# A change to a kernel

A Trainium2 kernel in raw Bass. Each change is traced through the code before it is run; then its result is given, and at the end why.

## The inputs

The reference program's inputs, by name, type and shape:

~~~text
x: float32 [4096, 256]
adj: int32 [4096, 4096]
L0_gnn_W_self: float32 [256, 256]
L0_gnn_b_self: float32 [256]
L0_gnn_W_nb: float32 [256, 256]
L0_gnn_b_nb: float32 [256]
L0_gnn_W_comb: float32 [512, 256]
L0_gnn_b_comb: float32 [256]
L0_ffn_Wg: float32 [256, 8]
L0_ffn_bg: float32 [8]
L0_ffn_W1: float32 [8, 256, 256]
L0_ffn_b1: float32 [8, 256]
L0_ffn_W2: float32 [8, 256, 256]
L0_ffn_b2: float32 [8, 256]
~~~

## The kernel

This version passes the check below. Parts that the changes do not touch are left out, as marked.

~~~python
import math
from contextlib import ExitStack
import concourse.bass as bass
from concourse import mybir
ALU = mybir.AluOpType
ACT = mybir.ActivationFunctionType
AX = mybir.AxisListType
F32 = mybir.dt.float32
F16 = mybir.dt.float16
F8 = mybir.dt.float8e4
BF16 = mybir.dt.bfloat16
I32 = mybir.dt.int32
U32 = mybir.dt.uint32
P = 128
Q = 32
G = P // Q
EPS = 1e-5
XS = 2.0 ** 11
def gnn_moe_kernel(nc, x, adj, W_self, b_self, W_nb, b_nb, W_comb, b_comb, Wg, bg, W1, b1, W2, b2, out):
    N, D = x.shape
    E, _, H = W1.shape
    NT = N // P
    B = 4
    NG = NT // B
    KT = D // P
    NQ = N // G
    TT = 2 * P
    CAP = N + TT
    ET = (2 * N + E * (TT - 1)) // TT
    EA = -(-(N - E * (TT - 1)) // TT)
    EB = ET - EA
    DUM = ET - 2 * N // TT
    ROWS = E * CAP + DUM * TT
    RW = D + 4
    TOK, EXP0, W0, DW = D, D + 1, D + 2, D + 3
    SEG = NG // 2 + 1
    RUNS = SEG * E
    def done_by(k):
        return (2 * B * P * (max(k, NG // 2 - 1) + 1) + E * (TT - 1)) // TT
    assert D == H == 2 * P and N % (G * P) == 0 and E == 8 and B == 4
    xs_dram = nc.dram_tensor("dispatched", (ROWS, RW), F32, kind="Internal").ap()
    yp_dram = nc.dram_tensor("pair_out", (2 * N, D), F32, kind="Internal").ap()
# ... lines 43 to 47 left out
    with ExitStack() as ctx:
        def sb(name, shape, dt):
            return ctx.enter_context(nc.sbuf_tensor(name, shape, dt))
        def sem(name):
            return ctx.enter_context(nc.semaphore(name))
        bank = [ctx.enter_context(nc.psum_tensor(f"bank{i}", [P, 512], F32)) for i in range(8)]
# ... lines 54 to 60 left out
        cbank = bank[1]
# ... lines 62 to 79 left out
        wg_f = sb("wg_f", [P, KT, E], F32)
# ... lines 81 to 83 left out
        bcol = sb("bcol", [P, 2, KT], F32)
# ... lines 85 to 88 left out
        ones = sb("ones", [P, P], F16)
# ... lines 90 to 134 left out
        NQT = N // TT
# ... lines 136 to 149 left out
        RY = 8
# ... lines 151 to 159 left out
        def cut_setup(n):
            cuts[0] += n
            assert cuts[0] <= 2 * E * KT * H
            return setup_mem[:, cuts[0] - n:cuts[0]]
        wraw = cut_setup(4 * KT * D).rearrange("p (w t n) -> p w t n", w=4, t=KT)
# ... lines 165 to 169 left out
        identf = cut_setup(P)
        bbig = cut_setup(2 * KT * P).rearrange("p (w t n) -> p w t n", w=2, t=KT)
        ZR = 8
        zT = cut_setup(ZR * 2 * KT * P).bitcast(F16).rearrange("p (r h q n) -> p r h q n", r=ZR, h=2, q=2 * KT)
        b2_bc = z_flat[:, :].bitcast(F32)[:, 0:E * H].rearrange("p (e n) -> p e n", e=E)
        ring = stage[:, :, :, :].rearrange("p a b c -> p (a b c)").bitcast(F32)
        def cut(n):
            cuts[1] += n
            assert cuts[1] <= 8 * NQ
            return ring[:, cuts[1] - n:cuts[1]]
        R = 8
# ... lines 181 to 189 left out
        Y = len(yin)
        late = z_lo[:, :, :].rearrange("p t n -> p (t n)").bitcast(F32)
        taken = [0]
        def cut_late(n):
            taken[0] += n
            assert taken[0] <= NT * D // 2
            return late[:, taken[0] - n:taken[0]]
# ... lines 197 to 203 left out
        passed = cut_late(2 * RUNS).rearrange("p (a r) -> p a r", a=2)
        col = cut_late(2)
        runi = cut_late(EB).bitcast(I32)
        diag = cut_late(EB).bitcast(F16).rearrange("p (a t) -> p a t", a=2)
        tabps = fold[0][:, 0:2 * EB]
        etp16 = [b_[:, :].bitcast(F16) for b_ in tps]
        mask32 = [mask[:, i].rearrange("p b j -> p (b j)").bitcast(U32).rearrange("p (b k w) -> p b k w", b=G, k=NG) for i in range(2)]
        maskT32 = [maskT[:, i].bitcast(U32).rearrange("p (k b w) -> p b k w", b=G, k=NG) for i in range(4)]
        maskT8 = [maskT[:, i].rearrange("p (k m e) -> p k m e", k=NG, e=B) for i in range(4)]
        s_w, s_small, s_bc, s_b12 = sem("weights_loaded"), sem("small_loaded"), sem("rows_of_biases_loaded"), sem("expert_biases_loaded")
        s_x = [sem("x0_loaded"), sem("x1_loaded"), sem("x2_loaded"), sem("x4_loaded"), sem("x6_loaded")]
        s_iot, s_b2 = sem("table_iotas"), sem("b2_loaded")
        s_io, s_cst, s_idt, s_pad = sem("iotas"), sem("constants"), sem("identity"), sem("pad_rows")
        s_wtp, s_wtc, s_fold, s_wfh, s_scw = (sem(n) for n in (
            "weights_transposed", "wT_copied", "weights_folded", "fold_hi", "fold_scales"))
        s_gi = sem("gather_indices")
        s_fmx, s_fmr, s_fch, s_wf, s_bb, s_cp, s_cb = (sem(n) for n in (
            "fold_max", "fold_max_sums", "fold_chain", "fold_split", "bias_spread", "const_product", "const_row"))
        s_st, s_ve, s_rs, s_nb = sem("stats_chain"), sem("variance"), sem("rstd"), sem("norm_scales")
        s_xhA, s_xhP, s_ztp, s_zth, s_ztl = (sem(n) for n in (
            "normalised_by_scalar", "normalised_by_pool", "z_transposed", "zT_hi", "zT_lo"))
        s_up, s_sp, s_uh, s_ul, s_self, s_sfc = (sem(n) for n in (
            "neighbour_product", "self_product", "neighbour_hi", "neighbour_lo", "self_copied", "self_and_const"))
        s_adj = [sem(f"adj_loaded{i}") for i in range(4)]
        s_mD, s_mA, s_T, s_mm = sem("mask_by_vector"), sem("mask_by_scalar"), sem("mask_transposed"), sem("neighbours_summed")
        s_dg, s_ts, s_x1, s_s2, s_ve2, s_rs2 = (sem(n) for n in (
            "degree_chain", "acc_read", "x1_made", "stats2_chain", "variance2", "rstd2"))
        s_xh2, s_hi2, s_lo2, s_tp2, s_xT2, s_lgp = (sem(n) for n in (
            "normalised2", "hi2", "lo2", "transposed2", "transposed2_copied", "logits_product"))
        s_lg = sem("logits")
        s_rc, s_both, s_sl, s_rkp, s_slot = (sem(n) for n in ("route_chain", "one_hots", "slot_chain", "ranks", "slots"))
        s_sc = [sem("first_half_dispatched"), sem("second_half_dispatched")]
        s_ew, s_emx, s_emr, s_ech, s_es, s_eh, s_el = (sem(n) for n in (
            "expert_weights_loaded", "expert_max", "expert_max_sums", "expert_chain", "expert_scales",
            "expert_hi", "expert_lo"))
        s_tch, s_tab, s_dum = (sem(n) for n in ("table_chain", "tables", "dummies_written"))
        s_padw, s_gap, s_pow, s_eb = sem("pads_written"), sem("logit_gaps"), sem("gap_powers"), sem("power_base")
        s_er = [sem(f"expert_rows_loaded{i}") for i in range(R)]
        s_etp, s_idc, s_exT, s_ehp, s_eg, s_ehi, s_elo, s_eyp, s_ey = (sem(n) for n in (
            "e_transposed", "e_numbers_copied", "e_transposed_copied", "e_hidden_product", "e_hidden", "e_hidden_hi", "e_hidden_lo",
            "e_out_product", "e_out"))
        s_ysc = [sem(f"outputs_scattered{i}") for i in range(RY)]
        s_padr, s_yh, s_tdg, s_tps = sem("pad_places"), sem("last_half_of_pairs_loaded"), sem("table_columns"), sem("table_spread")
        s_g2, s_gt = sem("gate_steps"), sem("outputs_weighted")
        s_yl, s_o1, s_o2, s_out = [sem(f"pairs_loaded{i}") for i in range(Y)], sem("first_added"), sem("second_added"), sem("out_written")
        class Chain:
            def __init__(self, eng, s, base):
                self.eng, self.s, self.base, self.n = eng, s, base, 0
            def __call__(self, ins):
                self.n += 1
                ins.then_inc(self.s, 1)
                self.eng.wait_ge(self.s, self.base + self.n)
        def flat(a, t):
            return a[:, at(t), :].rearrange("p o n -> p (o n)")
        def spread(a, n=B):
            return a[:, :].rearrange("p (o e) -> p o e", o=1).to_broadcast((P, n, E))
        def at(t, n=1):
            return slice(t, t + n) if isinstance(t, int) else bass.ds(t, n)
        def div(t, u, known, lag, n):
            return (known - lag) // n if known is not None else (unroll[0] // n) * kreg[0] + (u - lag) // n
        kreg, unroll = [None], [B]
        X1, NORM, LOGIT, SCORE, HOT, SLOT = 3, 4, 5, 6, 9, 11
        PT, PL, PR = 2, 3, 8
        EMAX, ESCALE, ESPLIT, PM = 3, 4, 5, 2
        GATE_STEPS = NT + SLOT - B + 1
        def steps(eng, step, peel, end, total=None, tail=0):
            run(eng, step, None, end)
        def run(eng, step, loops, end, n=B, done=0):
            for t in range(done, end):
                step(t, t, t)
        LAST_RANKS, EARLY_PE, EARLY_DVE = NT + PR - B, 1, 1
        TAB1 = EA
        def live(known, lag, total=None):
            total = NT if total is None else total
            return known is None or 0 <= known - lag < total
        def write_pad(eng, e):
            row = eng.value_load(padrow[0:1, e:e + 1], min_val=0, max_val=ROWS - TT)
            eng.dma_start(xs_dram[bass.ds(row, TT), :].rearrange("(p s) n -> p s n", s=2),
                          pad[:, :, :].to_broadcast((P, 2, RW))).then_inc(s_padw, 16)
        OWN, PAIRS, AHEAD = 2 * B, NT // 2, 5
        UNIT = 2.0 ** -19
        def z_row(t):
            return z_hi[:, at(t), 0:D].rearrange("p o d -> p (o d)")
        def pair(ps):
            return ps[:, :].rearrange("p (a d) -> p a d", a=2)
        def x_row(t):
            return rows_f[:, at(t), 0:D].rearrange("p o d -> p (o d)")
        MASKS, HELD = (0, 2, 5, 8, 11, 13), 4
        FIRST = len(MASKS)
        def load_experts(eng, held, lags, t, u, known):
            kept = {j: r for j, r in held.get("tiles", {}).items() if u > 0}
            held["tiles"] = {}
            for lag in lags:
                if live(known, lag, ET):
                    held[lag] = kept.get(u - lag)
                    if held[lag] is None:
                        held[lag] = eng.value_load(tab[0:1, 1, at(t - lag)], min_val=0, max_val=E - 1)
                    kept[u - lag] = held[lag]
            held["tiles"] = {j: r for j, r in kept.items() if j > u - max(lags)}
        XCUT = (0, 1, 2, 4, 6, NG)
        def load_x(eng, i, quadrants):
            a, b = XCUT[i:i + 2]
            for g in quadrants:
                eng.dma_start(x_sb[Q * g:Q * g + Q, B * a:B * b, :].rearrange("p (k e) d -> p k (e d)", e=B),
                              x_v[g, a:b].rearrange("k c n -> c k n")).then_inc(s_x[i], 16)
        def write_half(eng, h):
            eng.wait_ge(s_o2, NG + h)
            t = NT - B + h * B // 2
            for g in range(G):
                eng.dma_start(out_v[g, NG - 1, :, h * B // 2 * D:(h + 1) * B // 2 * D],
                              x_sb[Q * g:Q * g + Q, t:t + B // 2, :].rearrange("p e d -> p (e d)")).then_inc(s_out, 16)
        def apart(eng):
            eng.nop(nofuse=True)
        block = ctx.enter_context(nc.Block())
        @block.sync
        def _(sp):
            for w, m in enumerate((W_self, W_nb)):
                sp.dma_start(wraw[:, w], m.rearrange("(t p) n -> p t n", p=P)).then_inc(s_w, 16)
            for i in range(3):
                load_x(sp, i, (0, 1))
            sp.dma_start(wg_f[:, :, :], Wg.rearrange("(t p) n -> p t n", p=P)).then_inc(s_small, 16)
            for w, b_ in enumerate((b_self, b_nb)):
                sp.dma_start(bcol[:, w, :], b_.rearrange("(t p) -> p t", p=P), allow_slow_non_contiguous=True).then_inc(s_small, 16)
            for i in range(3, len(XCUT) - 1):
                load_x(sp, i, (0, 1))
            def load_adj(t):
                s = 2 * (t % 2)
                if t >= 2:
                    sp.wait_ge(s_mD, t - 1)
                for b in range(2):
                    for g in (0, 2, 1, 3):
                        sp.dma_start(stage[Q * g:Q * g + Q, s, b, :], adj_v[t // B, t % B, g, :, b, :]).then_inc(s_adj[s], 16)
            def load_expert(k):
                if k:
                    sp.wait_ge(s_el, 2 * k)
                for w, m in enumerate((W1, W2)):
                    sp.dma_start(wst[:, w], m[k].rearrange("(t p) n -> p t n", p=P)).then_inc(s_ew, 16)
            def write_dummy(i):
                q = E * CAP + i * TT
                sp.dma_start(xs_dram[q:q + TT, :].rearrange("(p s) n -> p s n", s=2),
                             pad[:, :, :].to_broadcast((P, 2, RW))).then_inc(s_dum, 16)
            for t in range(NT):
                load_adj(t)
                if t == 0:
                    sp.dma_start(const_bc[:, :], b_comb.rearrange("(o n) -> o n", o=1).to_broadcast((P, D))).then_inc(s_bc, 16)
                    sp.dma_start(bg_bc[:, :], bg.rearrange("(o n) -> o n", o=1).to_broadcast((P, E))).then_inc(s_bc, 16)
                if t % B == 3:
                    load_expert((t - 3) // B)
# ... lines 352 to 392 left out
            def write_out(k):
                sp.wait_ge(s_o2, k + 1)
                for g in range(G):
                    sp.dma_start(out_v[g, k], x_sb[Q * g:Q * g + Q, B * k:B * k + B, :].rearrange("p e d -> p (e d)")).then_inc(s_out, 16)
# ... lines 397 to 408 left out
        def _(pool):
# ... lines 410 to 416 left out
            gp.iota(tio[:, :], [[1, EA]], base=0, **small).then_inc(s_iot, 1)
            gp.iota(tileP[:, :], [[0, 1]], base=0, channel_multiplier=TT, allow_small_or_imprecise_dtypes=True).then_inc(s_iot, 1)
            gp.memset(ebase[:, :, :], math.e).then_inc(s_eb, 1)
            gp.iota(row32[:, :, TOK:TOK + 1], [[2 * B * P, NG], [2, B], [0, 1]], base=0, channel_multiplier=2 * B).then_inc(s_io, 1)
# ... lines 421 to 430 left out
            def rstd(k):
                pool.wait_ge(s_ve, k + 1)
                gp.tensor_tensor(rs[:, at(B * k, B)], ve[:, at(B * k, B)], mhalf[:, :], ALU.pow).then_inc(s_rs, 1)
                pool.wait_ge(s_rs, k + 1)
                gp.tensor_tensor(nbx[:, at(B * k, B)], mean[:, at(B * k, B)], rs[:, at(B * k, B)], ALU.mult).then_inc(s_nb, 1)
            def gather(t):
                s = 2 * (t % 2) + 1
                if t >= 2:
                    pool.wait_ge(s_mA, t - 1)
                for b in (2, 3):
                    gp.indirect_dma_start(
                        out=stage[:, s, b - 2, :], out_offset=None, in_=adj_q[:, :],
                        in_offset=bass.IndirectOffsetOnAxis(ap=gidx[:, 0:1], axis=0),
                        element_offset=(b * NQ + t // B * P + t % B) * N).then_inc(s_adj[s], 16)
            def dispatch(t):
                pool.wait_ge(s_lo2, t + 1)
                pool.wait_ge(s_hi2, t + 1)
                pool.wait_ge(s_slot, t // B + 1)
                for c in range(2):
                    gp.indirect_dma_start(
                        out=xs_dram[:, :], out_offset=bass.IndirectOffsetOnAxis(ap=slot[:, t, c:c + 1], axis=0),
                        in_=rows_f[:, t, :], in_offset=None).then_inc(s_sc[t // (NT // 2)], 16)
            def powers_of_e(k):
                if k == 0:
                    pool.wait_ge(s_eb, 1)
                pool.wait_ge(s_gap, k + 1)
                gp.tensor_tensor(egap[:, :, :], ebase[:, :, :], dgap[:, :, :], ALU.pow).then_inc(s_pow, 1)
            def normalise(t):
                gp.tensor_scalar(x_row(t), flat(x_sb, t), rs[:, at(t)], nbx[:, at(t)], ALU.mult, ALU.add).then_inc(s_xhP, 1)
            def self_and_const(k):
                if k == 0:
                    pool.wait_ge(s_cb, 1)
                pool.wait_ge(s_self, 2 * k + 2)
                gp.tensor_tensor(rows_f[:, at(B * k, B), 0:D], rows_f[:, at(B * k, B), 0:D],
                                 const_bc[:, :].rearrange("p (o d) -> p o d", o=1).to_broadcast((P, B, D)), ALU.add).then_inc(s_sfc, 1)
            for k in range(NG):
                rstd(k)
                if k == 1:
                    gather(0)
                if k >= OWN // B:
                    pool.wait_ge(s_nb, k + 1)
                    for t in range(B * k, B * k + B):
                        normalise(t)
                if k in (3, 5, 6):
                    gather((3, 5, 6).index(k) + 1)
            pool.dma_start(b1c[:, :, :], b1.rearrange("e (t p) -> p e t", p=P), allow_slow_non_contiguous=True).then_inc(s_b12, 16)
            self_and_const(0)
            self_and_const(1)
            gather(4)
            self_and_const(2)
            self_and_const(3)
            gather(5)
            self_and_const(4)
            self_and_const(5)
            gather(6)
            self_and_const(6)
            gather(7)
            self_and_const(7)
            LAST_POWERS = NT + X1
            sent = 0
            for s in range(GATE_STEPS + 1):
                if s > HOT and s % B == (HOT + 1) % B and (s - HOT) // B < NG - 1:
                    powers_of_e((s - HOT) // B)
                if s == LAST_POWERS:
                    powers_of_e(NG - 1)
                if 0 <= s - X1 < NT:
                    t = s - X1
                    pool.wait_ge(s_ve2, t + 1)
                    gp.tensor_tensor(rs[:, t:t + 1], ve[:, t:t + 1], mhalf[:, 0:1], ALU.pow).then_inc(s_rs2, 1)
                if PL + 2 <= s < NT:
                    pool.wait_ge(s_lgp, s - PL - 1)
                if FIRST <= s < NT - 2:
                    gather(s + 2)
                for _ in range(1 if s < NT - 2 else 2):
                    if sent < B * ((s - SLOT + (s == LAST_POWERS - 1)) // B + 1):
                        dispatch(sent)
                        sent += 1
            def scatter(t):
                a = t % RY
                pool.wait_ge(s_idc, t + 1)
                pool.wait_ge(s_gt, t + 1)
                for s in range(2):
                    gp.indirect_dma_start(
                        out=yp_dram[:, :], out_offset=bass.IndirectOffsetOnAxis(ap=enum[:, a, s:s + 1], axis=0),
                        in_=ysb[:, a, s, :], in_offset=None, bounds_check=2 * N - 1, oob_is_err=False).then_inc(s_ysc[a], 16)
# ... lines 516 to 518 left out
        def _(act):
            sc = nc.scalar
            act.dma_start(wraw[:, 2:4].rearrange("p w t n -> p (w t) n"),
                          W_comb.rearrange("(t p) n -> p t n", p=P)).then_inc(s_w, 16)
            for i in range(len(XCUT) - 1):
                load_x(act, i, (2, 3))
            act.wait_ge(s_cst, 1)
            sc.activation(unused[:, :], m100[:, :], ACT.Sigmoid)
            def masks(t, u, known):
                s = 2 * (u % 2) + 1
                act.wait_ge(s_adj[s], 32 * (div(t, u, known, 0, 2) + 1))
                if known is None or known >= 2:
                    act.wait_ge(s_T, t - 1)
                apart(act)
                sc.activation(mask[:, u % 2, 2:4, :], stage[:, s], ACT.Sigmoid, bias=m100[:, 0:1], scale=200.0,
                              saturate=False).then_inc(s_mA, 1)
            def normalise(k):
                act.wait_ge(s_nb, k + 1)
                for t in range(B * k, B * k + B):
                    sc.activation(x_row(t), flat(x_sb, t), ACT.Identity, bias=nbx[:, at(t)], scale=rs[:, at(t)]).then_inc(s_xhA, 1)
            def zt_hi(i):
                act.wait_ge(s_ztp, i + 1)
                if i >= ZR:
                    act.wait_ge(s_sp, i - ZR + 1)
                sc.copy(zT[:, i % ZR, 0].rearrange("p q n -> p (q n)"), zps[i % 3][:, :]).then_inc(s_zth, 1)
# ... lines 544 to 546 left out
            for k in range(OWN // B):
                normalise(k)
            for i in range(AHEAD - 1):
                zt_hi(i)
            act.wait_ge(s_scw, 2)
            for w in range(KT):
                sc.activation(wf[:, 0, w, :], fold[w][:, :], ACT.Copy, scale=scw[:, 0:1]).then_inc(s_wfh, 1)
            zt_hi(AHEAD - 1)
            for i in range(PAIRS):
                act.wait_ge(s_up, i + 1)
                sc.activation(z_hi[:, at(2 * i, 2), 0:D], pair(ups[i % 2]), ACT.Copy, scale=UNIT).then_inc(s_uh, 1)
                act.wait_ge(s_sp, i + 1)
                sc.activation(rows_f[:, at(2 * i, 2), 0:D], pair(sps[i % 2]), ACT.Copy, scale=scw[:, 2:3]).then_inc(s_self, 1)
                if i + AHEAD < PAIRS:
                    zt_hi(i + AHEAD)
                if i in MASKS:
                    t = MASKS.index(i)
                    masks(t, t, t)
            def main_step(t, u, known):
                if live(known, LOGIT):
                    act.wait_ge(s_tp2, t - LOGIT + 1)
                    if known is None or known - LOGIT >= 1:
                        act.wait_ge(s_lgp, t - LOGIT)
                    apart(act)
                    sc.copy(xT[:, :], tp2[:, :]).then_inc(s_xT2, 1)
                if live(known, NORM):
                    act.wait_ge(s_xh2, t - NORM + 1)
                    apart(act)
                    sc.copy(row16[:, at(t - NORM), 0:D].rearrange("p o d -> p (o d)"), xh[:, (u - NORM) % 2, :]).then_inc(s_hi2, 1)
                if live(known, 0) and known >= FIRST:
                    masks(t, u, known)
                if u % B == ESPLIT % B and live(known, ESPLIT):
                    expert_hi(div(t, u, known, ESPLIT, B))
            def expert_hi(k):
                act.wait_ge(s_es, k + 1)
                for w in range(2):
                    sc.activation(w12[:, at(k), w, 0].rearrange("p o t n -> p (o t n)"), wst[:, w].rearrange("p t n -> p (t n)"),
                                  ACT.Copy, scale=s12[:, w:w + 1]).then_inc(s_eh, 1)
            steps(act, main_step, 3, NT + LOGIT, tail=1)
            sc.activation(unused[:, :], m100[:, :], ACT.Gelu)
            def gate_rows(j):
                a = j % RY
                act.wait_ge(s_ey, j + 1)
                act.wait_ge(s_idc, j + 1)
                apart(act)
                for s in range(2):
                    last = sc.activation(ysb[:, a, s, :], ysb[:, a, s, :], ACT.Copy, scale=gate[:, a, s:s + 1])
                last.then_inc(s_gt, 1)
# ... lines 595 to 611 left out
            GATED = 2
            act.wait_ge(s_tab, 2)
            act.wait_ge(s_b12, 16)
            steps(act, expert_step, 2, ET, ET)
            for t in range(ET - GATED, ET):
# ... lines 617 to 619 left out
        def _(dve):
# ... lines 621 to 633 left out
            def powers(ch, out_, inv, mx):
                ch(v.tensor_scalar(mx, mx, 1e-30, None, ALU.max))
                ch(v.tensor_scalar(out_.bitcast(U32), mx.bitcast(U32), 0x7F800000, None, ALU.bitwise_and))
                ch(v.reciprocal(inv, out_))
            dve.wait_ge(s_io, 5)
            v.tensor_scalar(identf[:, :], diff[:, :], 0.0, None, ALU.is_equal).then_inc(s_idt, 1)
            v.tensor_scalar(ident[:, :], diff[:, :], 0.0, None, ALU.is_equal).then_inc(s_idt, 1)
            v.tensor_scalar(upper[:, :], diff[:, :], 0.0, None, ALU.is_gt).then_inc(s_idt, 1)
            v.memset(ones[:, :], 1.0).then_inc(s_idt, 1)
            v.memset(m100[:, :], -100.0).then_inc(s_cst, 1)
            v.memset(onesE[:, :], 1.0).then_inc(s_cst, 1)
# ... lines 645 to 649 left out
            v.memset(cmin[:, 0:1], 0.0).then_inc(s_cst, 1)
            def stats(k):
                if k in XCUT:
                    dve.wait_ge(s_x[XCUT.index(k)], 16 * G)
                stats_a(k)
            def masks(t, u, known):
                s = 2 * (u % 2)
                if known is None or known >= 2:
                    dve.wait_ge(s_T, t - 1)
                dve.wait_ge(s_adj[s], 128 * (div(t, u, known, 0, 2) + 1))
                apart(dve)
                v.tensor_scalar(mask[:, u % 2, 0:2, :], stage[:, s], 0.0, None, ALU.is_gt, saturate=False).then_inc(s_mD, 1)
            def mask_transpose(t, u, known):
                dve.wait_ge(s_mD, t + 1)
                dve.wait_ge(s_mA, t + 1)
                if known is None or known >= 4:
                    dve.wait_ge(s_mm, t - 3)
                v.transpose(maskT32[u % 4], mask32[u % 2]).then_inc(s_T, 1)
            def zt_lo(i):
                dve.wait_ge(s_zth, i + 1)
                v.tensor_tensor(zT[:, i % ZR, 1].rearrange("p q n -> p (q n)"), zps[i % 3][:, :],
                                zT[:, i % ZR, 0].rearrange("p q n -> p (q n)"), ALU.subtract).then_inc(s_ztl, 1)
            def fold_max(t):
                dve.wait_ge(s_fold, t + 1)
                v.tensor_reduce(fmx[:, 2 * t:2 * t + 1], fold[t][:, :], AX.X, ALU.max, apply_absolute_value=True).then_inc(s_fmx, 1)
            stats(0)
            stats(1)
            stats(2)
            dve.wait_ge(s_small, 16 * 3)
            dve.wait_ge(s_idt, 4)
            v.tensor_reduce(fmx[:, 1:2], wg_f[:, :, :].rearrange("p t n -> p (t n)"), AX.X, ALU.max, apply_absolute_value=True).then_inc(s_fmx, 1)
            for w in range(2):
                for t in range(KT):
                    v.tensor_scalar(bbig[:, w, t, :], ones[:, :], bcol[:, w, t:t + 1], None, ALU.mult).then_inc(s_bb, 1)
            fold_max(0)
            stats(3)
            fold_max(1)
            zt_lo(0)
            zt_lo(1)
            dve.wait_ge(s_fmr, 1)
            ch = Chain(dve, s_fch, 0)
            ch(v.tensor_copy(fmr[:, :], fms))
            ch(v.tensor_tensor(fmr[:, 0:1], fmr[:, 0:1], fmr[:, 2:3], ALU.max))
            powers(ch, fp2[:, :], fin[:, :], fmr[:, 0:2])
            v.tensor_scalar(scw[:, 0:2], fin[:, :], 2.0 ** 14, None, ALU.mult).then_inc(s_scw, 1)
            v.tensor_scalar(scw[:, 2:4], fp2[:, :], 2.0 ** -14 / XS, None, ALU.mult).then_inc(s_scw, 1)
            v.tensor_scalar(scw[:, 4:5], fin[:, 0:1], 2.0 ** 14 * XS * UNIT, None, ALU.mult).then_inc(s_scw, 1)
            dve.wait_ge(s_scw, 3)
            v.tensor_scalar(wg_s[:, 0], wg_f[:, :, :], scw[:, 1:2], None, ALU.mult).then_inc(s_wf, 1)
            dve.wait_ge(s_wf, 1)
            v.scalar_tensor_tensor(wg_s[:, 1], wg_f[:, :, :], scw[:, 1:2], wg_s[:, 0], ALU.mult, ALU.subtract).then_inc(s_wf, 1)
            for t in range(KT):
                dve.wait_ge(s_wfh, t + 1)
                v.scalar_tensor_tensor(wf[:, 1, t, :], fold[t][:, :], scw[:, 0:1], wf[:, 0, t, :], ALU.mult, ALU.subtract).then_inc(s_wf, 1)
            for i in range(2, AHEAD):
                zt_lo(i)
            def const_row():
                dve.wait_ge(s_bc, 32)
                dve.wait_ge(s_cp, 1)
                v.tensor_tensor(const_bc[:, :], cbank[:, 0:D], const_bc[:, :], ALU.add).then_inc(s_cb, 1)
            for i in range(PAIRS):
                if i in (0, 2, 4, 6):
                    stats(NG // 2 + i // 2)
                dve.wait_ge(s_uh, i + 1)
                v.scalar_tensor_tensor(z_lo[:, at(2 * i, 2), :], pair(ups[i % 2]), UNIT, z_hi[:, at(2 * i, 2), 0:D],
                                       ALU.mult, ALU.subtract).then_inc(s_ul, 1)
                if i + AHEAD < PAIRS:
                    zt_lo(i + AHEAD)
                if i in MASKS:
                    t = MASKS.index(i)
                    masks(t, t, t)
                    if t < HELD:
                        mask_transpose(t, t, t)
                if i == 1:
                    const_row()
            def main_step(t, u, known):
                if live(known, NORM):
                    i = t - NORM
                    dve.wait_ge(s_rs2, i + 1)
                    if known is None or known - NORM >= 2:
                        dve.wait_ge(s_hi2, i - 1)
                    v.tensor_scalar(xh[:, (u - NORM) % 2, :], flat(x_sb, i), mv2[:, (u - NORM) % 4, 0:1], rs[:, at(i)],
                                    ALU.subtract, ALU.mult).then_inc(s_xh2, 1)
                if live(known, X1):
                    j, r, p = t - X1, (u - X1) % 4, acc[(u - X1) % 2]
                    dve.wait_ge(s_mm, j + 1)
                    v.tensor_scalar(sdeg[:, r:r + 1], p[:, D:D + 1], 1.0, scw[:, 4:5], ALU.max, ALU.mult).then_inc(s_dg, 1)
                    dve.wait_ge(s_dg, 2 * j + 1)
                    v.reciprocal(rdeg[:, r:r + 1], sdeg[:, r:r + 1]).then_inc(s_dg, 1)
                    dve.wait_ge(s_sfc, j // B + 1)
                    dve.wait_ge(s_dg, 2 * j + 2)
                    v.scalar_tensor_tensor(tsum[:, r % 2, :], p[:, 0:D], rdeg[:, r:r + 1], x_row(j), ALU.mult, ALU.add).then_inc(s_ts, 1)
                    dve.wait_ge(s_ts, j + 1)
                    v.scalar_tensor_tensor(flat(x_sb, j), tsum[:, r % 2, :], 0.0, flat(x_sb, j), ALU.max, ALU.add).then_inc(s_x1, 1)
                if live(known, NORM):
                    dve.wait_ge(s_hi2, i + 1)
                    v.tensor_tensor(row16[:, at(i), D:2 * D].rearrange("p o d -> p (o d)"), xh[:, (u - NORM) % 2, :],
                                    row16[:, at(i), 0:D].rearrange("p o d -> p (o d)"), ALU.subtract).then_inc(s_lo2, 1)
                if live(known, X1):
                    dve.wait_ge(s_x1, j + 1)
                    apart(dve)
                    v.bn_stats(st6[:, r, :], flat(x_sb, j)).then_inc(s_s2, 1)
                    dve.wait_ge(s_s2, 2 * j + 1)
                    apart(dve)
                    v.bn_aggr(mv2[:, r, :], st6[:, r, :]).then_inc(s_s2, 1)
                    dve.wait_ge(s_s2, 2 * j + 2)
                    v.tensor_scalar(ve[:, at(j)], mv2[:, r, 1:2], EPS, XS ** -2, ALU.add, ALU.mult).then_inc(s_ve2, 1)
                if FIRST <= known < NT:
                    masks(t, u, known)
                if HELD <= known < NT:
                    mask_transpose(t, u, known)
                if u % B == EMAX % B and live(known, EMAX):
                    expert_max(div(t, u, known, EMAX, B))
                if u % B == ESCALE % B and live(known, ESCALE):
                    expert_scales(div(t, u, known, ESCALE, B))
                if u % B == ESPLIT % B and live(known, ESPLIT):
                    expert_lo(div(t, u, known, ESPLIT, B))
                if live(known, SCORE):
                    i = t - SCORE
                    dve.wait_ge(s_lgp, i + 1)
                    v.scalar_tensor_tensor(lg[:, (u - SCORE) % B, :], lbank[(u - SCORE) % 2][:, 0:E], scw[:, 3:4], bg_bc[:, :],
                                           ALU.mult, ALU.add).then_inc(s_lg, 1)
                if u % B == HOT % B and live(known, HOT):
                    choose(div(t, u, known, HOT, B))
                if t == NT + SLOT - 2 * B - 1:
                    slots(NG - 2)
                elif u % B == SLOT % B and live(known, SLOT) and t != NT + SLOT - 2 * B:
                    slots(div(t, u, known, SLOT, B))
                if known in (NT - 3, NT - 2, NT - 1):
                    table_early(known - NT + 3)
            def expert_max(k):
                dve.wait_ge(s_ew, 32 * (k + 1))
                dve.wait_ge(s_b12, 16)
                for w in range(2):
                    v.tensor_reduce(emx[:, w:w + 1], wst[:, w].rearrange("p t n -> p (t n)"), AX.X, ALU.max, apply_absolute_value=True)
                v.tensor_reduce(emx[:, 2:3], flat(b1c, k), AX.X, ALU.max, apply_absolute_value=True).then_inc(s_emx, 1)
            def expert_scales(k):
                dve.wait_ge(s_emr, k + 1)
                ch = Chain(dve, s_ech, 5 * k)
                v.tensor_copy(ecl[:, 0:2], emr[:, 0:2])
                ch(v.tensor_copy(ecl[:, 2:3], emr[:, 2:3]))
                ch(v.scalar_tensor_tensor(ecl[:, 2:3], emr[:, 0:1], float(D), ecl[:, 2:3], ALU.mult, ALU.add))
                powers(ch, ep2[:, :], ein[:, :], ecl[:, :])
                v.tensor_scalar(sc1[:, at(k)], ep2[:, 0:1], 2.0 ** -14 / XS, None, ALU.mult)
                v.tensor_scalar(shs[:, at(k)], ein[:, 2:3], 2.0 ** 14, None, ALU.mult)
                v.scalar_tensor_tensor(sc2[:, at(k)], ep2[:, 2:3], 2.0 ** -28, ep2[:, 1:2], ALU.mult, ALU.mult)
                v.tensor_scalar(s12[:, :], ein[:, 0:2], 2.0 ** 14, None, ALU.mult).then_inc(s_es, 1)
            def expert_lo(k):
                dve.wait_ge(s_eh, 2 * k + 2)
                for w in range(2):
                    v.scalar_tensor_tensor(w12[:, at(k), w, 1].rearrange("p o t n -> p (o t n)"),
                                           wst[:, w].rearrange("p t n -> p (t n)"), s12[:, w:w + 1],
                                           w12[:, at(k), w, 0].rearrange("p o t n -> p (o t n)"),
                                           ALU.mult, ALU.subtract).then_inc(s_el, 1)
# ... lines 804 to 827 left out
            HN = 6 + B - 1
# ... lines 829 to 847 left out
            TCH = (0, 6, 9)
# ... lines 849 to 870 left out
            LCH = 10
# ... lines 872 to 891 left out
            LATE_OPS = 11
            def table_late():
                mine = slice(EA, ET)
                dve.wait_ge(s_tps, 1)
                ch = Chain(dve, s_tch, LCH + LATE_OPS)
                ch(v.tensor_copy(runi, tabps[:, 0:EB]))
                ch(v.tensor_scalar(tab[:, 1, mine].bitcast(U32), runi.bitcast(U32), E - 1, None, ALU.bitwise_and))
                v.tensor_copy(texp[:, mine], tab[:, 1, mine])
                v.tensor_scalar(tab[:, 0, mine], tabps[:, EB:2 * EB], float(TT), None, ALU.mult).then_inc(s_tab, 2)
# ... lines 901 to 941 left out
            COMBINE = (32, 33, 35, 36, 38, 41)
            def combine(k):
                dve.wait_ge(s_yl[k % Y], 16 * (k // Y + 1))
                xk = x_sb[:, B * k:B * k + B, :]
                v.tensor_tensor(xk, xk, yin[k % Y][:, :, 0, :], ALU.add).then_inc(s_o1, 1)
                dve.wait_ge(s_o1, k + 1)
                v.tensor_tensor(xk, xk, yin[k % Y][:, :, 1, :], ALU.add).then_inc(s_o2, 1)
# ... lines 949 to 964 left out
        def _(pe):
            mm = nc.tensor.matmul
            PARTS = ((0, 0), (1, 0), (0, 1))
            pe.wait_ge(s_idt, 1)
            pe.wait_ge(s_w, 48)
            for w in range(2):
                for kt in range(KT):
                    for dt in range(KT):
                        last = nc.tensor.transpose(wps[w][:, kt * D + dt * P:kt * D + dt * P + P],
                                                   wraw[:, w, dt, kt * P:kt * P + P], identf[:, :])
                last.then_inc(s_wtp, 1)
            def fold_weights(dt):
                for w in range(2):
                    for kt in range(KT):
                        last = mm(fold[dt][:, w * D:w * D + D], wT[:, w, kt, dt * P:dt * P + P], wraw[:, 2 + w, kt, :],
                                  start=(kt == 0), stop=(kt == KT - 1))
                last.then_inc(s_fold, 1)
            def z_transpose(i):
                for t in (2 * i, 2 * i + 1):
                    if t < OWN:
                        pe.wait_ge(s_xhA, t + 1)
                    else:
                        pe.wait_ge(s_xhP, t - OWN + 1)
                if i >= 3:
                    pe.wait_ge(s_ztl, i - 2)
                apart(pe)
                for t in (0, 1):
                    for kt in range(KT):
                        q = KT * t + kt
                        last = nc.tensor.transpose(zps[i % 3][:, q * P:q * P + P], rows_f[:, 2 * i + t, kt * P:kt * P + P], identf[:, :])
                last.then_inc(s_ztp, 1)
            pe.wait_ge(s_wtc, 2)
            fold_weights(0)
            fold_weights(1)
            z_transpose(0)
            z_transpose(1)
            pe.wait_ge(s_fmx, 3)
            pe.wait_ge(s_idt, 4)
            mm(fms, ones[:, :], fmx[:, 0:3], start=True, stop=True).then_inc(s_fmr, 1)
            z_transpose(2)
            z_transpose(3)
            pe.wait_ge(s_bb, 2 * KT)
            pe.wait_ge(s_scw, 1)
            for w in range(2):
                for kt in range(KT):
                    last = mm(cbank[:, 0:D], bbig[:, w, kt, :], wraw[:, 2 + w, kt, :],
                              start=(w + kt == 0), stop=(w + kt == KT))
            last.then_inc(s_cp, 1)
            z_transpose(4)
            def neighbours(u, half, first):
                n = NT // 2
                for i in range(n * half, n * half + n):
                    if first:
                        pe.wait_ge(s_ul, i // 2 + 1)
                    a = maskT8[u % 4][:, i // B, :, i % B]
                    mm(acc[u % 2][:, 0:D + 1], a, z_hi[:, i, :], start=(i == 0), stop=False)
                    last = mm(acc[u % 2][:, 0:D], a, z_lo[:, i, :], start=False, stop=(i == NT - 1))
                return last
            def product(out_, lhs, w, first, final):
                n = 0
                for xp, wp in PARTS:
                    for kt in range(KT):
                        last = mm(out_, lhs(xp * KT + kt), w(wp, kt), start=(first and n == 0), stop=(final and n == 3 * KT - 1))
                        n += 1
                return last
            def ranks(t, u, known):
                if u % B == PR % B and live(known, PR):
                    k = div(t, u, known, PR, B)
                    pe.wait_ge(s_both, k + 1)
                    mm(rbank[:, 0:B * E], upper[:, :], both[:, :, :].rearrange("p b e -> p (b e)"), start=True, stop=False)
                    mm(rbank[:, 0:B * E], ones[:, :], base[:, 0:B, :].rearrange("p b e -> p (b e)"), start=False, stop=True)
                    mm(tbank, ones[:, :], base[:, B, :], start=True, stop=True).then_inc(s_rkp, 1)
            def main_step(t, u, known):
                if live(known, 0):
                    pe.wait_ge(s_T, t + 1)
                    if known is None or known >= 2:
                        pe.wait_ge(s_ts, t - 1)
                    apart(pe)
                    neighbours(u, 0, known == 0)
                if u % B == PM and PM <= known < NT + PM:
                    k = div(t, u, known, PM, B)
                    pe.wait_ge(s_emx, k + 1)
                    mm(emr, ones[:, :], emx[:, 0:3], start=True, stop=True).then_inc(s_emr, 1)
                if live(known, 0):
                    neighbours(u, 1, known == 0).then_inc(s_mm, 1)
                if t >= NT:
                    ranks(t, u, known)
                if live(known, PT):
                    j = t - PT
                    pe.wait_ge(s_lo2, j + 1)
                    if known is None or known - PT >= 1:
                        pe.wait_ge(s_xT2, j)
                    apart(pe)
                    for q in range(2 * KT):
                        last = nc.tensor.transpose(tp2[:, q * P:q * P + P],
                                                   row16[:, at(j), q * P:q * P + P].rearrange("p o d -> p (o d)"), ident[:, :])
                    last.then_inc(s_tp2, 1)
                if live(known, PL):
                    j = t - PL
                    pe.wait_ge(s_xT2, j + 1)
                    if known is None or known - PL >= 2:
                        pe.wait_ge(s_lg, j - 1)
                    product(lbank[(u - PL) % 2][:, 0:E], lambda q: xT[:, q * P:q * P + P], lambda wp, kt: wg_s[:, wp, kt, :],
                            True, True).then_inc(s_lgp, 1)
                if t < NT:
                    ranks(t, u, known)
            pe.wait_ge(s_wf, KT + 2)
            for i in range(PAIRS):
                pe.wait_ge(s_ztl, i + 1)
                if i >= 2:
                    pe.wait_ge(s_ul, i - 1)
                    pe.wait_ge(s_self, i - 1)
                for ps, cols, done in ((ups[i % 2], slice(D, 2 * D), s_up), (sps[i % 2], slice(0, D), s_sp)):
                    for t in range(2):
                        last = product(ps[:, t * D:t * D + D], lambda q: zT[:, i % ZR, q // KT, t * KT + q % KT, :],
                                       lambda wp, kt: wf[:, wp, kt, cols], True, True)
                    last.then_inc(done, 1)
                if i + AHEAD < PAIRS:
                    z_transpose(i + AHEAD)
            pe.wait_ge(s_cst, 6)
            steps(pe, main_step, 3, LAST_RANKS)
            expert_of = {}
            def expert_step(t, u, known):
                if known == TAB1:
                    pe.wait_ge(s_tab, 4)
                if known == 1:
                    pe.wait_ge(s_lg, NT - 1)
                if known == 2:
                    pe.wait_ge(s_slot, NG)
                load_experts(pe, expert_of, (1, 2), t, u, known)
                if live(known, 0, ET):
                    a = u % R
                    pe.wait_ge(s_er[a], 16 * (div(t, u, known, 0, R) + 1))
# ... lines 1098 to 1101 left out
                    last.then_inc(s_etp, 1)
                if live(known, 1, ET):
                    j, r = t - 1, (u - 1) % 2
                    pe.wait_ge(s_exT, j + 1)
                    ex = expert_of[1]
                    for h in range(KT):
                        n = 0
                        for xp, wp in PARTS:
                            for kt in range(KT):
                                w = w12[:, bass.ds(ex, 1), 0, wp, kt, h * P:h * P + P].rearrange("p o n -> p (o n)")
                                last = mm(hps[2 * r + h][:, 0:TT], w, exT[:, r, (xp * KT + kt) * TT:(xp * KT + kt + 1) * TT],
                                          start=(n == 0), stop=(n == 3 * KT - 1))
                                n += 1
                        last.then_inc(s_ehp, 1)
                if known == 1:
                    pe.wait_ge(s_tdg, 1)
                    mm(tabps, ones[:, :], diag[:, :, :].rearrange("p a t -> p (a t)"), start=True, stop=True).then_inc(s_tps, 1)
                if known == 2:
                    pe.wait_ge(s_tab, 4)
                if live(known, 2, ET):
                    j, r = t - 2, (u - 2) % 2
                    ex = expert_of[2]
# ... lines 1124 to 1141 left out
_INS = ['x', 'adj', 'L0_gnn_W_self', 'L0_gnn_b_self', 'L0_gnn_W_nb', 'L0_gnn_b_nb', 'L0_gnn_W_comb', 'L0_gnn_b_comb',
        'L0_ffn_Wg', 'L0_ffn_bg', 'L0_ffn_W1', 'L0_ffn_b1', 'L0_ffn_W2', 'L0_ffn_b2']
def kernel(**inputs):
# ... lines 1145 to 1150 left out
    for name in _INS:
        a = _np.ascontiguousarray(inputs[name])
        arrays[f"in_{name}_dram"] = a
        args.append(nc.dram_tensor(f"in_{name}_dram", a.shape, _mybir.dt.from_np(a.dtype), kind="ExternalInput").ap())
    args.append(nc.dram_tensor("out_0_dram", inputs['x'].shape, _mybir.dt.float32, kind="ExternalOutput").ap())
# ... lines 1156 to 1159 left out
~~~

## The check

Each version is built for the chip and then run in the instruction-level simulator with its race detector on. The run must end, and the outputs must be finite and agree with the reference within bounds. A version can fail by a data race, a semaphore race, a deadlock, NaN or inf, wrong values, a read of memory that it has not written, or a refusal by the build. The simulator fills memory that was never written with NaN and refuses most reads of bytes that still belong to an earlier tile.

## Change 1, to the kernel above

~~~diff
--- before.py
+++ after.py
@@ -288,8 +288,8 @@
             return ps[:, :].rearrange("p (a d) -> p a d", a=2)
         def x_row(t):
             return rows_f[:, at(t), 0:D].rearrange("p o d -> p (o d)")
-        MASKS, HELD = (0, 2, 5, 8, 11, 13), 4
-        FIRST = len(MASKS)
+        MASKS, HELD, MADE = (3, 5, 7, 9, 11, 13), 4, 2
+        STATS = {0: 4, 1: 5, 2: 6, 4: 7}
         def load_experts(eng, held, lags, t, u, known):
             kept = {j: r for j, r in held.get("tiles", {}).items() if u > 0}
             held["tiles"] = {}
@@ -319,13 +319,12 @@
         def _(sp):
             for w, m in enumerate((W_self, W_nb)):
                 sp.dma_start(wraw[:, w], m.rearrange("(t p) n -> p t n", p=P)).then_inc(s_w, 16)
-            for i in range(3):
+            load_x(sp, 0, (0, 1))
+            sp.dma_start(wg_f[:, :, :], Wg.rearrange("(t p) n -> p t n", p=P)).then_inc(s_small, 16)
+            for i in range(1, len(XCUT) - 1):
                 load_x(sp, i, (0, 1))
-            sp.dma_start(wg_f[:, :, :], Wg.rearrange("(t p) n -> p t n", p=P)).then_inc(s_small, 16)
             for w, b_ in enumerate((b_self, b_nb)):
-                sp.dma_start(bcol[:, w, :], b_.rearrange("(t p) -> p t", p=P), allow_slow_non_contiguous=True).then_inc(s_small, 16)
-            for i in range(3, len(XCUT) - 1):
-                load_x(sp, i, (0, 1))
+                sp.dma_start(bcol[:, w, :], b_.rearrange("(t p) -> p t", p=P), allow_slow_non_contiguous=True).then_inc(s_bc, 16)
             def load_adj(t):
                 s = 2 * (t % 2)
                 if t >= 2:
@@ -471,20 +470,20 @@
                     pool.wait_ge(s_nb, k + 1)
                     for t in range(B * k, B * k + B):
                         normalise(t)
-                if k in (3, 5, 6):
-                    gather((3, 5, 6).index(k) + 1)
+                if k in (3, 6, 7):
+                    gather((3, 6, 7).index(k) + 1)
             pool.dma_start(b1c[:, :, :], b1.rearrange("e (t p) -> p e t", p=P), allow_slow_non_contiguous=True).then_inc(s_b12, 16)
             self_and_const(0)
+            gather(4)
             self_and_const(1)
-            gather(4)
             self_and_const(2)
+            gather(5)
             self_and_const(3)
-            gather(5)
+            gather(6)
             self_and_const(4)
             self_and_const(5)
-            gather(6)
+            gather(7)
             self_and_const(6)
-            gather(7)
             self_and_const(7)
             LAST_POWERS = NT + X1
             sent = 0
@@ -499,9 +498,9 @@
                     gp.tensor_tensor(rs[:, t:t + 1], ve[:, t:t + 1], mhalf[:, 0:1], ALU.pow).then_inc(s_rs2, 1)
                 if PL + 2 <= s < NT:
                     pool.wait_ge(s_lgp, s - PL - 1)
-                if FIRST <= s < NT - 2:
-                    gather(s + 2)
-                for _ in range(1 if s < NT - 2 else 2):
+                if HELD <= s < NT - 2 - MADE:
+                    gather(s + 2 + MADE)
+                for _ in range(1 if s < NT - 2 - MADE else 2):
                     if sent < B * ((s - SLOT + (s == LAST_POWERS - 1)) // B + 1):
                         dispatch(sent)
                         sent += 1
@@ -573,8 +572,8 @@
                     act.wait_ge(s_xh2, t - NORM + 1)
                     apart(act)
                     sc.copy(row16[:, at(t - NORM), 0:D].rearrange("p o d -> p (o d)"), xh[:, (u - NORM) % 2, :]).then_inc(s_hi2, 1)
-                if live(known, 0) and known >= FIRST:
-                    masks(t, u, known)
+                if HELD <= known < NT - MADE:
+                    masks(t + MADE, u + MADE, known + MADE)
                 if u % B == ESPLIT % B and live(known, ESPLIT):
                     expert_hi(div(t, u, known, ESPLIT, B))
             def expert_hi(k):
@@ -675,17 +674,11 @@
             stats(0)
             stats(1)
             stats(2)
-            dve.wait_ge(s_small, 16 * 3)
-            dve.wait_ge(s_idt, 4)
+            fold_max(0)
+            dve.wait_ge(s_small, 16)
             v.tensor_reduce(fmx[:, 1:2], wg_f[:, :, :].rearrange("p t n -> p (t n)"), AX.X, ALU.max, apply_absolute_value=True).then_inc(s_fmx, 1)
-            for w in range(2):
-                for t in range(KT):
-                    v.tensor_scalar(bbig[:, w, t, :], ones[:, :], bcol[:, w, t:t + 1], None, ALU.mult).then_inc(s_bb, 1)
-            fold_max(0)
-            stats(3)
             fold_max(1)
             zt_lo(0)
-            zt_lo(1)
             dve.wait_ge(s_fmr, 1)
             ch = Chain(dve, s_fch, 0)
             ch(v.tensor_copy(fmr[:, :], fms))
@@ -694,6 +687,7 @@
             v.tensor_scalar(scw[:, 0:2], fin[:, :], 2.0 ** 14, None, ALU.mult).then_inc(s_scw, 1)
             v.tensor_scalar(scw[:, 2:4], fp2[:, :], 2.0 ** -14 / XS, None, ALU.mult).then_inc(s_scw, 1)
             v.tensor_scalar(scw[:, 4:5], fin[:, 0:1], 2.0 ** 14 * XS * UNIT, None, ALU.mult).then_inc(s_scw, 1)
+            zt_lo(1)
             dve.wait_ge(s_scw, 3)
             v.tensor_scalar(wg_s[:, 0], wg_f[:, :, :], scw[:, 1:2], None, ALU.mult).then_inc(s_wf, 1)
             dve.wait_ge(s_wf, 1)
@@ -701,15 +695,22 @@
             for t in range(KT):
                 dve.wait_ge(s_wfh, t + 1)
                 v.scalar_tensor_tensor(wf[:, 1, t, :], fold[t][:, :], scw[:, 0:1], wf[:, 0, t, :], ALU.mult, ALU.subtract).then_inc(s_wf, 1)
+            dve.wait_ge(s_idt, 4)
             for i in range(2, AHEAD):
                 zt_lo(i)
+            stats(3)
+            def biases():
+                dve.wait_ge(s_bc, 32)
+                for w in range(2):
+                    for t in range(KT):
+                        v.tensor_scalar(bbig[:, w, t, :], ones[:, :], bcol[:, w, t:t + 1], None, ALU.mult).then_inc(s_bb, 1)
             def const_row():
-                dve.wait_ge(s_bc, 32)
+                dve.wait_ge(s_bc, 64)
                 dve.wait_ge(s_cp, 1)
                 v.tensor_tensor(const_bc[:, :], cbank[:, 0:D], const_bc[:, :], ALU.add).then_inc(s_cb, 1)
             for i in range(PAIRS):
-                if i in (0, 2, 4, 6):
-                    stats(NG // 2 + i // 2)
+                if i in STATS:
+                    stats(STATS[i])
                 dve.wait_ge(s_uh, i + 1)
                 v.scalar_tensor_tensor(z_lo[:, at(2 * i, 2), :], pair(ups[i % 2]), UNIT, z_hi[:, at(2 * i, 2), 0:D],
                                        ALU.mult, ALU.subtract).then_inc(s_ul, 1)
@@ -717,10 +718,12 @@
                     zt_lo(i + AHEAD)
                 if i in MASKS:
                     t = MASKS.index(i)
+                    if 0 < t <= HELD:
+                        mask_transpose(t - 1, t - 1, t - 1)
                     masks(t, t, t)
-                    if t < HELD:
-                        mask_transpose(t, t, t)
                 if i == 1:
+                    biases()
+                if i == 4:
                     const_row()
             def main_step(t, u, known):
                 if live(known, NORM):
@@ -754,10 +757,10 @@
                     v.bn_aggr(mv2[:, r, :], st6[:, r, :]).then_inc(s_s2, 1)
                     dve.wait_ge(s_s2, 2 * j + 2)
                     v.tensor_scalar(ve[:, at(j)], mv2[:, r, 1:2], EPS, XS ** -2, ALU.add, ALU.mult).then_inc(s_ve2, 1)
-                if FIRST <= known < NT:
-                    masks(t, u, known)
                 if HELD <= known < NT:
                     mask_transpose(t, u, known)
+                if HELD <= known < NT - MADE:
+                    masks(t + MADE, u + MADE, known + MADE)
                 if u % B == EMAX % B and live(known, EMAX):
                     expert_max(div(t, u, known, EMAX, B))
                 if u % B == ESCALE % B and live(known, ESCALE):
@@ -996,21 +999,20 @@
             pe.wait_ge(s_wtc, 2)
             fold_weights(0)
             fold_weights(1)
-            z_transpose(0)
-            z_transpose(1)
+            for i in range(3):
+                z_transpose(i)
             pe.wait_ge(s_fmx, 3)
             pe.wait_ge(s_idt, 4)
             mm(fms, ones[:, :], fmx[:, 0:3], start=True, stop=True).then_inc(s_fmr, 1)
-            z_transpose(2)
-            z_transpose(3)
-            pe.wait_ge(s_bb, 2 * KT)
-            pe.wait_ge(s_scw, 1)
-            for w in range(2):
-                for kt in range(KT):
-                    last = mm(cbank[:, 0:D], bbig[:, w, kt, :], wraw[:, 2 + w, kt, :],
-                              start=(w + kt == 0), stop=(w + kt == KT))
-            last.then_inc(s_cp, 1)
-            z_transpose(4)
+            for i in range(3, AHEAD):
+                z_transpose(i)
+            def const_product():
+                pe.wait_ge(s_bb, 2 * KT)
+                for w in range(2):
+                    for kt in range(KT):
+                        last = mm(cbank[:, 0:D], bbig[:, w, kt, :], wraw[:, 2 + w, kt, :],
+                                  start=(w + kt == 0), stop=(w + kt == KT))
+                last.then_inc(s_cp, 1)
             def neighbours(u, half, first):
                 n = NT // 2
                 for i in range(n * half, n * half + n):
@@ -1081,6 +1083,8 @@
                     last.then_inc(done, 1)
                 if i + AHEAD < PAIRS:
                     z_transpose(i + AHEAD)
+                if i == 3:
+                    const_product()
             pe.wait_ge(s_cst, 6)
             steps(pe, main_step, 3, LAST_RANKS)
             expert_of = {}
~~~

### Trace

1. Hunks in order.
   - `MASKS` becomes (3,5,7,9,11,13), `MADE = 2` and `STATS` are added, `FIRST` goes.
   - SP: the `wg_f` load moves up and stays alone on `s_small` among the printed loads. The two `bcol` loads move after all x loads and now increment `s_bc`.
   - Pool: the gathers move among `rstd` and `self_and_const`, and the main loop gathers `s + 4`.
   - Act: `masks` runs two steps ahead in the main loop.
   - DVE prologue: `fold_max(0)` is earlier, the `s_small` wait is 16, `zt_lo(1)` and `stats(3)` are later. `biases()` waits `s_bc` 32 and `const_row` waits 64.
   - DVE pair loop: stats 4 to 7 follow `STATS`, and a transpose trails its mask by one. Main loop: transpose first, then masks two ahead.
   - PE: `z_transpose` is reordered, and `const_product` runs at i == 3 without the `s_scw` wait.

2. `s_small`. DVE now needs only `wg_f`, whose DMA gives 16, and `dve.wait_ge(s_small, 16)` is that whole total in the printed lines. The old 48 covered three DMAs. This wait is sound.

3. `s_bc`. The incrementers are two `bcol` DMAs, 16 each, then `const_bc` and `bg_bc`, 16 each, for a total of 64. The SP program issues the `bcol` pair, enters `for t in range(NT)`, runs `load_adj(0)`, then issues the other two. Does anything make SP stop between the pairs? In `load_adj` the only wait is under `if t >= 2`, so t = 0 has none. All four can be in flight together.

4. Which increments can satisfy `dve.wait_ge(s_bc, 32)` in `biases()`? The two `bcol` DMAs in full are one way. Another is 16 from `const_bc`, 15 from `bg_bc` and 1 from an early `bcol` engine. The Trainium skill page on DMA says completion is not FIFO per issuing engine, and that two in-flight DMAs sharing a semaphore let a wait pass before the earlier one has landed. Being issued earlier on SP therefore closes nothing.

5. Does another line order it? In `biases()` the next instruction reads `bcol[:, w, t:t + 1]` with only that wait before it. DVE has by then waited on `s_x`, `s_small`, `s_fmr`, `s_uh` and others; none counts a `bcol` DMA. Nor do the printed waits hold back `const_bc` until `biases()` has passed. So value 32 is ambiguous: different increments can meet it, and `bcol` may be read before its bytes land. The 64 in `const_row` is the full total and is sound. This is a definite semaphore fault; the remaining places follow.

6. Early PE and DVE order. `z_transpose(0..2)` needs no `s_ztl` because that wait starts at i >= 3. `z_transpose(3)` needs `s_ztl` 1, from `zt_lo(0)`, which precedes DVE's `s_fmr` wait. `z_transpose(4)` needs 2, from `zt_lo(1)`, issued after the scw writes, whose inputs come from `fms`, already produced by PE. Act's `zt_hi(3)` needs only `z_transpose(3)`. No cycle forms here.

7. The removed waits. `s_idt` 4 moves later on DVE; `ones` is next read by DVE in `biases()`, after it, and PE keeps its own `pe.wait_ge(s_idt, 4)`. The removed `s_scw` wait before the `cbank` matmuls is covered by `pe.wait_ge(s_wf, KT + 2)` ahead of the pair loop, since DVE increments `s_wf` only after waiting `s_scw` 3. The bank aliases are mostly in unprinted lines.

8. Constant path. DVE calls `biases()` at i = 1, PE `const_product` after i = 3, DVE `const_row` at i = 4. PE at i = 3 needs `s_ul` 2 and `s_self` 2, and DVE at i = 4 needs `s_uh` 5. PE meets `s_bb` 4 and signals `s_cp` before DVE has to wait for it at the end of i = 4, so the order terminates.

9. Prologue masks.
   - i = 3: masks(0); gather(0) was issued at Pool k = 1.
   - i = 5: DVE transposes 0 then makes mask 1; gather(1) at k = 3 has no slot wait.
   - i = 7: mask 2 waits `s_T` 1, given at i = 5. gather(2) at k = 6 waits `s_mA` 1 from Act i = 3. Act i = 3 needs pair 8, tiles 16 and 17, normalised at k = 4, which comes earlier.
   - i = 9: gather(3) at k = 7 waits `s_mA` 2 from Act i = 5, whose pair 10 holds tiles 20 and 21 of k = 5.
   - i = 11 and 13: transposes 2 and 3 precede the masks that need `s_T` 3 and 4 (transpose 2 at i = 9, 3 at i = 11).
   - gather(7) waits `s_mA` 6, from i = 13, with no dependence back on itself.

10. Main-loop masks. At step 4 DVE transposes 4 (needs `s_mm` 1), then masks(6) waits `s_T` 5, just given. At step 29 it makes masks(31); steps 30 and 31 only transpose. Pool gathers 8 at s = 4 up to 31 at s = 27. At s = 4 Pool also waits `s_lgp` 1, which follows Act step 5's `xT` copy, before Act needs gather(8) at step 6.

11. SP against the earlier masks. `load_adj(8)` follows `load_expert(1)`, which waits `s_el` 2 from DVE step 5; masks(8) is at step 6. `load_adj(12)` likewise waits on step 9 and is used at step 10. Tight, yet without a cycle.

12. Stats. `stats(7)` at i = 4 feeds Pool k = 7, whose tiles 28 and 29 PE needs at i = 9. `stats(3)` precedes the loop, as tile 12 requires at PE i = 1. The body of `stats_a` is left out.

13. Weighing. No deadlock, illegal operand or missing writer appears in the printed lines. The fault is the wait for 32 of `s_bc`, with four unordered DMAs adding up to 64. The same line also leaves `bcol` unordered with its read, a data race, but the ambiguous wait is the root and is present on every schedule. The forecast is a semaphore race reported on `s_bc`.

Verdict before the run: it fails with a semaphore race (chance of passing: 5 in 100).

### Result

The version failed with a semaphore race.

~~~text
SemaphoreRace: DVE (I-4495) waits for semaphore $102 rows_of_biases_loaded >= 32, which can be met by SP (I-65) (incremented it to 16), SP (I-66) (incremented it to 32) and also by SP (I-75) (incremented it to 48), SP (I-76) (incremented it to 64): on hardware the wait may pass after either.
~~~

## Trying a fix

Steps 3 to 5 found this fault: SP I-65 and I-66 are the `bcol` loads, I-75 and I-76 those of `const_bc` and `bg_bc`, and DVE I-4495 is the wait in `biases()`. It must count all 64, as `const_row` does; no new semaphore is needed.

~~~diff
--- before.py
+++ after.py
@@ -701,5 +701,5 @@
             stats(3)
             def biases():
-                dve.wait_ge(s_bc, 32)
+                dve.wait_ge(s_bc, 64)
                 for w in range(2):
                     for t in range(KT):
~~~

The message puts the last increment at 64, so a wait for 64 admits only the landing of all four DMAs, and `bcol` is complete before its read. SP issues all four before its first wait, because `load_adj(0)` has none, so no cycle arises. The remaining risk is a second fault in left-out lines, such as a bank or memory shared with `cbank` or `bbig`, both of which are now used inside the pair loop. Chance of passing: 83 in 100.

The patched version passed the check.

The run confirms that waiting for 64 in `biases()` ends the reported race, and no second fault shows; the patched version was not run on a chip. The patch cures the fault but adds more order than needed: `bbig` now waits for `const_bc` and `bg_bc` too. "It must count all 64" holds only while the four loads share `s_bc`; a semaphore for the `bcol` loads alone would also do. Which loads the instruction numbers name is likely, since SP's order fits.

## Why change 1 failed

The deciding rule is from the Trainium skill's page on DMA: DMAs in flight on one semaphore finish engine by engine, so a partial count does not tell whose bytes have landed. Before the change the `bcol` loads were on `s_small`, waited for at its total of 48, and `s_bc` had just its two loads and a wait for 32. By the same page a chip could be harmed too: `bbig` could be built from `bcol` bytes not yet landed, giving a wrong constant row.

The trace in hindsight. Steps 3 to 5 decided it. Step 4's example of 16 from `const_bc`, 15 from `bg_bc` and 1 from a `bcol` engine does not fit the DMA page: an engine's increment lands only after that engine's earlier writes, so 16 from `const_bc` would mean that both `bcol` loads had landed. Its conclusion stands by another split: all four loads have 128 partitions outermost, which spreads each over 16 engines, and 8 engines that have finished all four give 32 while the other 8 may not have landed their part of `bcol`.

Step 10 is false in "At s = 4 Pool also waits `s_lgp` 1". The guard is `PL + 2 <= s` with `PL` 3, so the first such wait is at s = 5, for `s - PL - 1` = 1, and gather(8) at s = 4 has none. Its finding of no cycle there is unaffected.

The data race that step 13 adds on `bcol` has the same root, and the full total of 64 closes it. The patched version keeps the mask, gather, stats and PE order, so its pass bears out for the simulator that steps 6 to 12 found no fault there, though no run tested one of those hunks alone. Step 12 left `stats_a` unjudged.

To carry over. When a change moves a DMA's increment onto a semaphore that other DMAs in flight also raise, check for every wait on it that each increment the wait does not count is ordered after the wait, or after the increments that it counts; where neither holds, let the wait count that increment too, or give one of the two sides a semaphore of its own. Issue order on one queue is no such order.
